# A change to a kernel

A Trainium2 kernel in Tile. Each change is traced through the code before it is run; then its result is given, and at the end why.

## The inputs

From the reference program:

~~~python
kernel_name = 'mk_conv_preact_d2_conv_nhwc128_6dbc7b'
~~~

The reference program's inputs, by name, type and shape:

~~~text
x: float32 [1, 256, 256, 128]
L0_conv_mask: float32 [1, 256, 256]
L0_conv_gamma: float32 [128]
L0_conv_beta: float32 [128]
L0_conv_Wq: float32 [128, 256]
L0_conv_Wk: float32 [128, 256]
L0_conv_Wv: float32 [128, 256]
L0_conv_Wb: float32 [128, 4]
L0_conv_Wu: float32 [128, 256]
L0_conv_bu: float32 [256]
L0_conv_Wo: float32 [256, 128]
L0_conv_bo: float32 [128]
L1_conv_w_in: float32 [512, 128]
L1_conv_conv_w: float32 [256, 1, 3, 3]
L1_conv_conv_b: float32 [256]
L1_conv_x_proj_w: float32 [4, 40, 256]
L1_conv_dt_w: float32 [4, 256, 8]
L1_conv_dt_b: float32 [4, 256]
L1_conv_A_logs: float32 [1024, 16]
L1_conv_Ds: float32 [1024]
L1_conv_ln_w: float32 [256]
L1_conv_ln_b: float32 [256]
L1_conv_w_out: float32 [128, 256]
~~~

## The kernel

This version passes the check below. Parts that the changes do not touch are left out, as marked.

~~~python
from contextlib import ExitStack
import concourse.bass as bass
import concourse.tile as tile
from concourse import mybir
from concourse.masks import make_identity
from concourse._compat import with_exitstack
F32 = mybir.dt.float32
BF16 = mybir.dt.bfloat16
AF = mybir.ActivationFunctionType
ALU = mybir.AluOpType
AX = mybir.AxisListType
PSUM = bass.MemoryType.PSUM
DRAM = bass.MemoryType.DRAM
P = 128
S = 256
NT = S * S
D = 128
G = 32
H = 4
C = 64
DI = 256
NS = 16
R = 8
K = 4
T = 512
NCHUNK = NT // T
RB = 8
RS = 16
def rsqrt(nc, out, v, eps, neg_half):
    nc.gpsimd.tensor_scalar(out, v, eps, None, ALU.add)
    nc.gpsimd.tensor_tensor(out, out, neg_half.to_broadcast(list(out.shape)), ALU.pow)
def group_norm_finish(nc, pool, psum, stats, nblk, ones, neg_half):
    agg = pool.tile([P, G, 2], F32, name="gn_agg")
    for g in range(G):
        nc.vector.bn_aggr(agg[:, g, :], stats[:, g, :, :].rearrange("p b s -> p (b s)"))
    mean = pool.tile([P, G], F32, name="gn_mean")
    ps = psum.tile([P, G], F32, name="gn_ps", tag="gn_ps")
    nc.tensor.matmul(ps, ones, agg[:, :, 0], start=True, stop=True)
    nc.vector.tensor_copy(mean, ps)
    var = pool.tile([P, G], F32, name="gn_var")
# ... lines 41 to 43 left out
    ps2 = psum.tile([P, G], F32, name="gn_ps2", tag="gn_ps")
    nc.tensor.matmul(ps2, ones, var, start=True, stop=True)
    rstd = pool.tile([P, G], F32, name="gn_rstd")
    nc.vector.tensor_copy(rstd, ps2)
    rsqrt(nc, rstd, rstd, 1e-5, neg_half)
    m_row = pool.tile([P, G, D // G], F32, name="gn_m_row")
    r_row = pool.tile([P, G, D // G], F32, name="gn_r_row")
# ... lines 51 to 53 left out
@with_exitstack
def attention_and_scan_kernel(
    ctx: ExitStack,
    tc: tile.TileContext,
# ... lines 58 to 72 left out
    x_projT,
    dt_wT,
    dt_b,
    A_logs,
    Ds,
    ln_w,
# ... lines 79 to 81 left out
):
    nc = tc.nc
    dram = ctx.enter_context(tc.tile_pool(name="dram", bufs=1, space=DRAM))
    xT_d = dram.tile([D, NT], F32, name="xT_d")
    pb_d = dram.tile([H, NT], F32, name="pb_d")
    x2_d = dram.tile([NT, D], F32, name="x2_d")
    xc_d = dram.tile([NT, DI], F32, name="xc_d")
    z_d = dram.tile([DI, NT], F32, name="z_d")
    y_d = {k: dram.tile([NT, DI], F32, name=f"y{k}_d") for k in (0, 1, 3)}
    const = ctx.enter_context(tc.tile_pool(name="const", bufs=1))
    ident = const.tile([P, P], F32, name="ident")
    make_identity(nc, ident)
    ones = const.tile([P, P], F32, name="ones")
    nc.vector.memset(ones, 1.0 / P)
    neg_half = const.tile([P, 1], F32, name="neg_half")
    nc.vector.memset(neg_half, -0.5)
    front = ExitStack()
    stats2 = front.enter_context(tc.tile_pool(name="gn2", bufs=1)).tile(
# ... lines 100 to 102 left out
    J = 64
    NBA = NT // (P * J)
    gn1 = layer0.enter_context(tc.tile_pool(name="gn1", bufs=1))
    with tc.tile_pool(name="gx", bufs=3) as gx, tc.tile_pool(
        name="gps", bufs=1, space=PSUM
    ) as gps:
        stats1 = gx.tile([P, G, NBA, 6], F32, name="stats1", bufs=1)
        for b in range(NBA):
            xt = gx.tile([P, J, D], F32, name="xt")
            nc.sync.dma_start(
                xt, x[b * P * J : (b + 1) * P * J, :].rearrange("(p j) c -> p j c", p=P)
            )
            for g in range(G):
                nc.vector.bn_stats(stats1[:, g, b, :], xt[:, :, 4 * g : 4 * g + 4])
        m1, r1 = group_norm_finish(nc, gn1, gps, stats1, NBA, ones, neg_half)
    wl0 = layer0.enter_context(tc.tile_pool(name="wl0", bufs=1))
    wq_s = wl0.tile([D, H * C], F32, name="wq_s")
    wk_s = wl0.tile([D, H * C], F32, name="wk_s")
    wv_s = wl0.tile([D, H * C], F32, name="wv_s")
    wu_s = wl0.tile([D, H * C], F32, name="wu_s")
    wb_s = wl0.tile([D, H], F32, name="wb_s")
    wo_s = wl0.tile([P, 2, D], F32, name="wo_s")
    bo_s = wl0.tile([P, D], F32, name="bo_s")
    bu_s = wl0.tile([P, 2], F32, name="bu_s")
    gamma_s = wl0.tile([D, 1], F32, name="gamma_s")
    beta_s = wl0.tile([D, 1], F32, name="beta_s")
    for t, src in (
        (wb_s, Wb),
        (gamma_s, gamma),
        (beta_s, beta),
        (wq_s, Wq),
        (wk_s, Wk),
# ... lines 135 to 141 left out
    NSL = 2 * RB
    BT = RB * S
    with tc.tile_pool(name="ln", bufs=3) as ln, tc.tile_pool(
        name="lnps", bufs=3, space=PSUM
    ) as lnps:
        for b in range(S // RB):
            xb = ln.tile([P, NSL, D], F32, name="xb")
# ... lines 149 to 151 left out
            xg = ln.tile([P, NSL, D], F32, name="xg")
# ... lines 153 to 158 left out
            st = ln.tile([P, NSL, 6], F32, name="st")
            mv = ln.tile([P, NSL, 2], F32, name="mv")
# ... lines 161 to 164 left out
            rs = ln.tile([P, NSL], F32, name="rs")
# ... lines 166 to 175 left out
            xT = ln.tile([D, BT], F32, name="xT")
            pb = ln.tile([H, BT], F32, name="pb")
            for q in range(NSL // 4):
                tp = lnps.tile([D, 512], F32, name="tp")
# ... lines 180 to 187 left out
                pp = lnps.tile([H, 512], F32, name="pp")
# ... lines 189 to 192 left out
    with tc.tile_pool(name="abias", bufs=1) as ab:
        bias = ab.tile([P, 2, H, S], F32, name="bias")
# ... lines 195 to 199 left out
        mnat = ab.tile([P, 2, S], F32, name="mnat")
        nc.sync.dma_start(mnat, mask.rearrange("(t q) v -> q t v", q=P))
        maskT = ab.tile([P, 2, S], F32, name="maskT")
        with tc.tile_pool(name="mps", bufs=1, space=PSUM) as mps:
            mt = mps.tile([P, 2, S], F32, name="mt")
# ... lines 205 to 212 left out
        mb = ab.tile([P, 2, S], F32, name="mb")
# ... lines 214 to 216 left out
        with tc.tile_pool(name="ablk", bufs=2) as blk, tc.tile_pool(
            name="arow", bufs=2
        ) as row, tc.tile_pool(name="aps", bufs=2, space=PSUM) as aps:
            for b in range(S // RB):
                xT = blk.tile([D, BT], F32, name="xTa")
                nc.sync.dma_start(xT, xT_d[:, b * BT : (b + 1) * BT])
                xres = blk.tile([P, NSL, D], F32, name="xres")
# ... lines 224 to 226 left out
                x2 = blk.tile([P, NSL, D], F32, name="x2")
                fu = blk.tile([P, 2, BT], F32, name="fu")
                for q in range(BT // 512):
                    cols = slice(q * 512, (q + 1) * 512)
                    for w in range(2):
                        pj = aps.tile([P, 512], F32, name="pj", tag="pj")
# ... lines 233 to 238 left out
                for q in range(BT // 512):
                    cols = slice(q * 512, (q + 1) * 512)
                    qT = row.tile([P, 2, 512], F32, name="qT")
                    kT = row.tile([P, 2, 512], F32, name="kT")
                    vt = row.tile([P, 4, H * C], F32, name="vt")
                    for w in range(2):
                        pj = aps.tile([P, 512], F32, name="pjq", tag="pj")
# ... lines 246 to 249 left out
                        pj = aps.tile([P, 512], F32, name="pjk", tag="pj")
# ... lines 251 to 254 left out
                    for w in range(2):
                        pj = aps.tile([P, 2, H * C], F32, name="pjv", tag="pj")
# ... lines 257 to 262 left out
                    for rr in range(2):
                        r = 2 * q + rr
                        c0 = rr * S
                        mx = row.tile([P, H, 2], F32, name="mx")
                        sm = row.tile([P, H, 2], F32, name="sm")
                        at = row.tile([P, H, 2, S], F32, name="at")
                        for h in range(H):
                            hp = (h % 2) * C
                            sc = aps.tile([P, 2, S], F32, name="sc")
# ... lines 272 to 298 left out
                        av = aps.tile([P, 2, S], F32, name="av", tag="av")
                        for h in range(H):
                            hp = (h % 2) * C
                            tp = aps.tile([P, 2, S], F32, name="atp")
# ... lines 303 to 309 left out
                            aT = row.tile([P, 2, S], F32, name="aT", bufs=3)
# ... lines 311 to 322 left out
                        gt = row.tile([P, 2, S], F32, name="gt")
                        nc.vector.tensor_mul(gt, av, fu[:, :, r * S : (r + 1) * S])
                        wo = aps.tile([P, 2, D], F32, name="wo", tag="av")
# ... lines 326 to 334 left out
                        ob = row.tile([P, 2, D], F32, name="ob")
# ... lines 336 to 353 left out
    with tc.tile_pool(name="cw", bufs=1) as cw, tc.tile_pool(name="cs", bufs=2) as cs:
        win_s = cw.tile([D, 2 * DI], F32, name="win_s")
        nc.scalar.dma_start(win_s, w_inT)
        cw_s = cw.tile([P, 2, 9], F32, name="cw_s")
        nc.scalar.dma_start(cw_s, conv_w)
        cb_s = cw.tile([P, 2], F32, name="cb_s")
        nc.scalar.dma_start(cb_s, conv_b)
        diag = cw.tile([P, 2, 9, P], F32, name="diag")
# ... lines 362 to 366 left out
        m_col = cw.tile([P, 1], F32, name="m_col")
        r_col = cw.tile([P, 1], F32, name="r_col")
        with tc.tile_pool(name="g2", bufs=1) as g2, tc.tile_pool(
            name="g2ps", bufs=1, space=PSUM
        ) as g2ps:
            m2, r2 = group_norm_finish(nc, g2, g2ps, stats2, S // RB, ones, neg_half)
            for col, src in ((m_col, m2), (r_col, r2)):
                tp = g2ps.tile([P, P], F32, name="g2t", tag="g2t")
                nc.tensor.transpose(tp, src, ident)
                nc.vector.tensor_copy(col, tp[:, 0:1])
        cps = tc.tile_pool(name="cps", bufs=2, space=PSUM)
        cp = cps.__enter__()
        W = S + 2
        prev = None
        for i in range(S // RS):
            xi = cs.tile([P, 2, RS + 2, W], F32, name="xi")
# ... lines 383 to 394 left out
            while r < last:
# ... lines 396 to 398 left out
                xb = cs.tile([P, 4, D], F32, name="xbd", bufs=4)
# ... lines 400 to 402 left out
                tp = cp.tile([P, 512], F32, name="tpd", tag="tr")
                for j in range(2 * nr):
                    nc.tensor.transpose(tp[:, j * P : (j + 1) * P], xb[:, j, :], ident)
                xn = cs.tile([P, 512], F32, name="xn")
# ... lines 407 to 410 left out
                for h in range(2):
                    pj = cp.tile([P, 512], F32, name="pxi", tag="pj")
# ... lines 413 to 419 left out
                zt = cs.tile([P, 2, 512], F32, name="zt")
                for h in range(2):
                    pj = cp.tile([P, 512], F32, name="pz", tag="pj")
# ... lines 423 to 434 left out
            for q in range(RS // 2):
                xct = cs.tile([P, 4, DI], F32, name="xct")
                for h in range(2):
                    pc = cp.tile([P, 2, S], F32, name="pc", tag="pc")
                    for t in range(9):
                        dy, dx = divmod(t, 3)
                        nc.tensor.matmul(
                            pc,
                            diag[:, h, t, :],
# ... lines 444 to 447 left out
                    xcs = cs.tile([P, 512], F32, name="xcs")
                    nc.scalar.activation(
                        xcs,
                        pc.rearrange("p r w -> p (r w)"),
                        AF.Silu,
                        bias=cb_s[:, h : h + 1],
                    )
                    pt = cp.tile([P, 4, P], F32, name="pt", tag="pt")
                    for j in range(4):
                        nc.tensor.transpose(pt[:, j, :], xcs[:, j * P : (j + 1) * P], ident)
                    nc.vector.tensor_copy(xct[:, :, h * P : (h + 1) * P], pt)
                t0 = (RS * i + 2 * q) * S
                nc.sync.dma_start(
                    xc_d[t0 : t0 + 512, :].rearrange("(j p) d -> p j d", p=P), xct
                )
        cps.__exit__(None, None, None)
    front.close()
    sw = ctx.enter_context(tc.tile_pool(name="sw", bufs=1))
    xw_s = sw.tile([P, K, 2, P], F32, name="xw_s")
    nc.vector.memset(xw_s, 0.0)
    xw_in = sw.tile([P, K, 2, R + 2 * NS], F32, name="xw_in")
    nc.scalar.dma_start(xw_in, x_projT)
    for c0 in (0, 64, 96):
        nc.vector.tensor_copy(xw_s[:, :, :, c0 : c0 + 2 * NS], xw_in[:, :, :, R:])
    nc.vector.tensor_copy(xw_s[:, :, :, 32 : 32 + R], xw_in[:, :, :, :R])
    dtw_s = sw.tile([32 + R, K, DI], F32, name="dtw_s")
    nc.scalar.dma_start(dtw_s[32 : 32 + R], dt_wT)
    dtb_s = sw.tile([P, K, 2], F32, name="dtb_s")
    nc.scalar.dma_start(dtb_s, dt_b)
    A_s = sw.tile([P, K, 2, NS], F32, name="A_s")
    nc.scalar.dma_start(A_s, A_logs)
    nc.scalar.activation(A_s, A_s, AF.Exp)
    nc.vector.tensor_scalar(A_s, A_s, -1.0, None, ALU.mult)
    D_s = sw.tile([P, K, 2], F32, name="D_s")
    nc.scalar.dma_start(D_s, Ds)
    lnw_s = sw.tile([P, 2], F32, name="lnw_s")
    nc.scalar.dma_start(lnw_s, ln_w)
    lnb_s = sw.tile([P, 2], F32, name="lnb_s")
    nc.scalar.dma_start(lnb_s, ln_b)
    wout_s = sw.tile([P, 2, D], F32, name="wout_s")
    nc.scalar.dma_start(wout_s, w_outT)
    sel1 = sw.tile([P, 32], F32, name="sel1")
    nc.vector.tensor_add(sel1, ident[:, 0:32], ident[:, 64:96])
    nc.vector.tensor_add(sel1, sel1, ident[:, 96:128])
    sel = sw.tile([P, 32, P], BF16, name="sel")
    nc.vector.tensor_copy(sel, sel1.unsqueeze(2).to_broadcast([P, 32, P]))
    hst = sw.tile([P, 2, NS], F32, name="hst")
    io = ctx.enter_context(tc.tile_pool(name="io", bufs=2))
    wk = ctx.enter_context(tc.tile_pool(name="wk", bufs=3))
    sps = ctx.enter_context(tc.tile_pool(name="sps", bufs=2, space=PSUM))
    def tokens(ap, k, a):
        if k % 2 == 0:
            return ap[a : a + T, :].rearrange("(j p) d -> p j d", p=P)
        w0 = a // S
        return ap.rearrange("(i p w) d -> p w i d", p=P, w=S)[:, w0 : w0 + T // S, :, :]
    def prepare(k, a):
        rev = k >= 2
        xt = io.tile([P, 4, DI], F32, name="xtok")
        if k % 2 == 0:
            nc.sync.dma_start(xt, tokens(xc_d, k, a))
        else:
            for w in range(T // S):
                nc.sync.dma_start(xt[:, 2 * w : 2 * w + 2, :], tokens(xc_d, k, a)[:, w, :, :])
        xs = io.tile([P, 2, T], F32, name="xs")
        for h in range(2):
            tp = sps.tile([P, T], F32, name="tps", tag="mm")
            for j in range(4):
                nc.tensor.transpose(
                    tp[:, j * P : (j + 1) * P], xt[:, j, h * P : (h + 1) * P], ident
                )
            nc.scalar.copy(xs[:, h, ::-1] if rev else xs[:, h, :], tp)
        pd = sps.tile([P, T], F32, name="pd", tag="mm")
        for h in range(2):
            nc.tensor.matmul(pd, xw_s[:, k, h, :], xs[:, h, :], start=(h == 0), stop=(h == 1))
        bc = io.tile([P, T], BF16, name="bc")
        rem = io.tile([P, T], F32, name="rem")
        dtr = io.tile([32 + R, T], F32, name="dtr")
        nc.scalar.copy(dtr[32 : 32 + R, :], pd[32 : 32 + R, :])
        nc.scalar.copy(bc, pd)
        nc.vector.tensor_sub(rem[64:128, :], pd[64:128, :], bc[64:128, :])
        nc.scalar.copy(bc[64:128, :], rem[64:128, :])
        nc.vector.tensor_sub(bc[96:128, :], rem[96:128, :], bc[96:128, :])
        e = io.tile([P, 2, T], F32, name="e")
        delta = io.tile([P, 2, T], F32, name="delta")
        for h in range(2):
            pv = sps.tile([P, T], F32, name="pv", tag="mm")
            nc.tensor.matmul(
                pv,
                dtw_s[32 : 32 + R, k, h * P : (h + 1) * P],
                dtr[32 : 32 + R, :],
                start=True,
                stop=True,
            )
            nc.scalar.activation(e[:, h, :], pv, AF.Abs, bias=dtb_s[:, k, h : h + 1])
            nc.vector.tensor_scalar(
                delta[:, h, :], pv, dtb_s[:, k, h : h + 1], 0.0, ALU.add, ALU.max
            )
        nc.scalar.activation(e, e, AF.Exp, scale=-1.0)
        lg = io.tile([P, 2, T], F32, name="lg")
        nc.scalar.activation(lg, e, AF.Ln, bias=1.0)
        u = io.tile([P, 2, T], F32, name="u")
        nc.vector.tensor_scalar(u, e, 1.0, 1.0, ALU.add, ALU.subtract)
        nc.gpsimd.tensor_tensor(e, e, u, ALU.subtract)
        nc.gpsimd.tensor_tensor(lg, lg, e, ALU.add)
        nc.vector.tensor_add(delta, delta, lg)
        du = io.tile([P, 2, T], F32, name="du")
        nc.gpsimd.tensor_tensor(du, delta, xs, ALU.mult)
        return xs, bc, delta, du
    def recur(k, a, prepared, between):
        rev = k >= 2
        xs, bc, delta, du = prepared
        yp = [sps.tile([P, T], F32, name=f"yp{h}", bufs=1) for h in range(2)]
        for n in range(NS):
            if n in between:
                between[n]()
            bb = sps.tile([P, T], F32, name="bb", tag="bc", bufs=4)
            nc.tensor.matmul(bb, sel[:, n, :], bc, start=True, stop=True)
            cb = sps.tile([P, T], F32, name="cb", tag="bc", bufs=4)
            nc.tensor.matmul(cb, sel[:, NS + n, :], bc, start=True, stop=True)
            cc = wk.tile([P, T], F32, name="cc")
            nc.scalar.copy(cc, cb)
            dA = wk.tile([P, 2, T], F32, name="dA")
            for h in range(2):
                nc.scalar.activation(
                    dA[:, h, :], delta[:, h, :], AF.Exp, scale=A_s[:, k, h, n : n + 1]
                )
            bx = wk.tile([P, 2, T], F32, name="bx")
            nc.vector.tensor_tensor(
                bx, du, bb.unsqueeze(1).to_broadcast([P, 2, T]), ALU.mult
            )
            hs = wk.tile([P, 2, T], F32, name="hs")
            for h in range(2):
                nc.vector.tensor_tensor_scan(
                    hs[:, h, :], dA[:, h, :], bx[:, h, :], hst[:, h, n : n + 1], ALU.mult, ALU.add
                )
            nc.gpsimd.tensor_copy(hst[:, :, n : n + 1], hs[:, :, T - 1 : T])
            hc = wk.tile([P, 2, T], F32, name="hc")
            nc.gpsimd.tensor_tensor(
                hc, hs, cc.unsqueeze(1).to_broadcast([P, 2, T]), ALU.mult
            )
            for h in range(2):
                nc.tensor.matmul(
                    yp[h], ident, hc[:, h, :], start=(n == 0), stop=(n == NS - 1)
                )
        yo = io.tile([P, 2, T], F32, name="yo")
        for h in range(2):
            nc.vector.scalar_tensor_tensor(
                yo[:, h, ::-1] if rev else yo[:, h, :],
                xs[:, h, :],
                D_s[:, k, h : h + 1],
                yp[h],
                ALU.mult,
                ALU.add,
            )
        return yo
    def store(k, a, yo):
        yt = io.tile([P, 4, DI], F32, name="yt")
        if k == 2:
            ya, yb, yc = (io.tile([P, 4, DI], F32, name=f"yl{i}", bufs=1) for i in (0, 1, 3))
            for t, i in ((ya, 0), (yb, 1), (yc, 3)):
                nc.sync.dma_start(t, tokens(y_d[i], 0, a))
        for g in range(2):
            tp = sps.tile([P, 2, DI], F32, name="tpy", tag="mm")
            for j in range(2):
                for h in range(2):
                    nc.tensor.transpose(
                        tp[:, j, h * P : (h + 1) * P],
                        yo[:, h, (2 * g + j) * P : (2 * g + j + 1) * P],
                        ident,
                    )
            if k == 2:
                nc.vector.tensor_add(
                    yt[:, 2 * g : 2 * g + 2, :], tp, ya[:, 2 * g : 2 * g + 2, :]
                )
            else:
                nc.scalar.copy(yt[:, 2 * g : 2 * g + 2, :], tp)
        if k == 0:
            nc.sync.dma_start(tokens(y_d[k], k, a), yt)
        elif k != 2:
            for w in range(T // S):
                nc.sync.dma_start(tokens(y_d[k], k, a)[:, w, :, :], yt[:, 2 * w : 2 * w + 2, :])
        else:
            nc.gpsimd.tensor_tensor(yb, yb, yc, ALU.add)
            nc.gpsimd.tensor_tensor(yt, yt, yb, ALU.add)
            finish_chunk(a, yt)
    def finish_chunk(a, yt):
        st = io.tile([P, 4, 6], F32, name="yst")
        mv = io.tile([P, 4, 2], F32, name="ymv")
        for j in range(4):
            nc.vector.bn_stats(st[:, j, :], yt[:, j, :])
        for j in range(4):
            nc.vector.bn_aggr(mv[:, j, :], st[:, j, :])
        rs = io.tile([P, 4], F32, name="yrs")
        rsqrt(nc, rs, mv[:, :, 1], 1e-5, neg_half)
        for j in range(4):
            nc.vector.tensor_scalar(
                yt[:, j, :],
                yt[:, j, :],
                mv[:, j, 0:1],
                rs[:, j : j + 1],
                ALU.subtract,
                ALU.mult,
            )
        zt = io.tile([P, 2, T], F32, name="zl")
        nc.sync.dma_start(zt, z_d[:, a : a + T].rearrange("(h p) t -> p h t", p=P))
        xr = io.tile([P, 4, D], F32, name="xr")
        nc.sync.dma_start(xr, x2_d[a : a + T, :].rearrange("(j p) c -> p j c", p=P))
        gz = io.tile([P, 2, T], F32, name="gz", bufs=1)
        for h in range(2):
            tp = sps.tile([P, T], F32, name="tpz", tag="mm")
            for j in range(4):
                nc.tensor.transpose(
                    tp[:, j * P : (j + 1) * P], yt[:, j, h * P : (h + 1) * P], ident
                )
            nc.scalar.activation(
                gz[:, h, :], tp, AF.Identity, bias=lnb_s[:, h : h + 1], scale=lnw_s[:, h : h + 1]
            )
        nc.gpsimd.tensor_tensor(gz, gz, zt, ALU.mult)
        po = sps.tile([P, 4, D], F32, name="po", tag="mm")
        for j in range(4):
            for h in range(2):
                nc.tensor.matmul(
                    po[:, j, :],
                    gz[:, h, j * P : (j + 1) * P],
                    wout_s[:, h, :],
                    start=(h == 0),
                    stop=(h == 1),
                )
        nc.vector.tensor_add(xr, po, xr)
        nc.sync.dma_start(out[a : a + T, :].rearrange("(j p) c -> p j c", p=P), xr)
    steps = [
        (k, (NCHUNK - 1 - c if k >= 2 else c) * T) for k in (0, 1, 3, 2) for c in range(NCHUNK)
    ]
    prepared = {0: prepare(*steps[0])}
    scanned = {}
    for i, (k, a) in enumerate(steps):
        between = {}
        if i > 0:
            between[2] = lambda: store(*steps[i - 1], scanned.pop(i - 1))
        if i + 1 < len(steps):
            between[6] = lambda: prepared.update({i + 1: prepare(*steps[i + 1])})
        if i % NCHUNK == 0:
            nc.vector.memset(hst, 0.0)
        scanned[i] = recur(k, a, prepared.pop(i), between)
    store(*steps[-1], scanned.pop(len(steps) - 1))
def kernel(**inputs):
    import numpy as _np
    import concourse.bacc as _bacc
    import concourse.tile as _tile
    from concourse import mybir as _mybir
    from concourse.bass_utils import run_bass_kernel_spmd as _run
    def a0(name):
        return _np.asarray(inputs["L0_conv_" + name])
    def a1(name):
        return _np.asarray(inputs["L1_conv_" + name])
    def cols(v, n):
        return v.reshape((n, P) + v.shape[1:]).swapaxes(0, 1)
    ins = {
        "x": _np.asarray(inputs["x"]).reshape(NT, D),
        "mask": a0("mask").reshape(S, S),
        "gamma": a0("gamma").reshape(D, 1),
        "beta": a0("beta").reshape(D, 1),
        "Wq": a0("Wq"),
        "Wk": a0("Wk"),
        "Wv": a0("Wv"),
        "Wb": a0("Wb"),
        "Wu": a0("Wu"),
        "bu": cols(a0("bu"), 2),
        "Wo": a0("Wo"),
        "bo": a0("bo"),
        "w_inT": a1("w_in").T,
        "conv_w": cols(a1("conv_w").reshape(DI, 9), 2),
        "conv_b": cols(a1("conv_b"), 2),
        "x_projT": a1("x_proj_w").reshape(K, R + 2 * NS, 2, P).transpose(3, 0, 2, 1),
        "dt_wT": a1("dt_w").transpose(2, 0, 1),
        "dt_b": a1("dt_b").reshape(K, 2, P).transpose(2, 0, 1),
        "A_logs": a1("A_logs").reshape(K, 2, P, NS).transpose(2, 0, 1, 3),
        "Ds": a1("Ds").reshape(K, 2, P).transpose(2, 0, 1),
        "ln_w": cols(a1("ln_w"), 2),
        "ln_b": cols(a1("ln_b"), 2),
        "w_outT": cols(a1("w_out").T, 2),
    }
    nc = _bacc.Bacc("TRN2", target_bir_lowering=False, num_devices=1)
    arrays, args = {}, []
    for name, a in ins.items():
        a = _np.ascontiguousarray(a)
        arrays[f"in_{name}_dram"] = a
        args.append(
            nc.dram_tensor(
                f"in_{name}_dram", a.shape, _mybir.dt.from_np(a.dtype), kind="ExternalInput"
            ).ap()
        )
    args.append(nc.dram_tensor("out_0_dram", (NT, D), F32, kind="ExternalOutput").ap())
    with _tile.TileContext(nc) as tc:
        attention_and_scan_kernel(tc, *args)
    r = _run(nc, [arrays], core_ids=[0])
    return r.results[0]["out_0_dram"].reshape(1, S, S, D)
~~~

## The check

Each version is built for the chip and then run in the instruction-level simulator with its race detector on. The run must end, and the outputs must be finite and agree with the reference within bounds. A version can fail by a data race, a semaphore race, a deadlock, NaN or inf, wrong values, a read of memory that it has not written, or a refusal by the build. The simulator fills memory that was never written with NaN and refuses most reads of bytes that still belong to an earlier tile. Tile gives a tile its slot at its first write; tiles of one tag take their slots in the order in which the code first writes them, while other ready work may be reordered; a deadlock over slots is found when the kernel is built.

## Change 1, to the kernel above

~~~diff
--- before.py
+++ after.py
@@ -87,7 +87,7 @@
     x2_d = dram.tile([NT, D], F32, name="x2_d")
     xc_d = dram.tile([NT, DI], F32, name="xc_d")
     z_d = dram.tile([DI, NT], F32, name="z_d")
-    y_d = {k: dram.tile([NT, DI], F32, name=f"y{k}_d") for k in (0, 1, 3)}
+    y_d = {k: dram.tile([NT, DI], F32, name=f"y{k}_d") for k in (1, 2, 3)}
     const = ctx.enter_context(tc.tile_pool(name="const", bufs=1))
     ident = const.tile([P, P], F32, name="ident")
     make_identity(nc, ident)
@@ -462,20 +462,22 @@
                 )
         cps.__exit__(None, None, None)
     front.close()
+    NG = DI // 32
+    NI = 4
     sw = ctx.enter_context(tc.tile_pool(name="sw", bufs=1))
-    xw_s = sw.tile([P, K, 2, P], F32, name="xw_s")
-    nc.vector.memset(xw_s, 0.0)
     xw_in = sw.tile([P, K, 2, R + 2 * NS], F32, name="xw_in")
     nc.scalar.dma_start(xw_in, x_projT)
-    for c0 in (0, 64, 96):
-        nc.vector.tensor_copy(xw_s[:, :, :, c0 : c0 + 2 * NS], xw_in[:, :, :, R:])
-    nc.vector.tensor_copy(xw_s[:, :, :, 32 : 32 + R], xw_in[:, :, :, :R])
-    dtw_s = sw.tile([32 + R, K, DI], F32, name="dtw_s")
-    nc.scalar.dma_start(dtw_s[32 : 32 + R], dt_wT)
+    dtw_s = sw.tile([R, K, DI], F32, name="dtw_s")
+    nc.scalar.dma_start(dtw_s, dt_wT)
     dtb_s = sw.tile([P, K, 2], F32, name="dtb_s")
     nc.scalar.dma_start(dtb_s, dt_b)
-    A_s = sw.tile([P, K, 2, NS], F32, name="A_s")
-    nc.scalar.dma_start(A_s, A_logs)
+    A_s = sw.tile([P, K, 2, 4, NI], F32, name="A_s")
+    for j in range(4):
+        for q in range(4):
+            nc.sync.dma_start(
+                A_s[32 * j : 32 * j + 32, :, :, q, :],
+                A_logs[32 * q : 32 * q + 32, :, :, NI * j : NI * j + NI],
+            )
     nc.scalar.activation(A_s, A_s, AF.Exp)
     nc.vector.tensor_scalar(A_s, A_s, -1.0, None, ALU.mult)
     D_s = sw.tile([P, K, 2], F32, name="D_s")
@@ -486,28 +488,62 @@
     nc.scalar.dma_start(lnb_s, ln_b)
     wout_s = sw.tile([P, 2, D], F32, name="wout_s")
     nc.scalar.dma_start(wout_s, w_outT)
-    sel1 = sw.tile([P, 32], F32, name="sel1")
-    nc.vector.tensor_add(sel1, ident[:, 0:32], ident[:, 64:96])
-    nc.vector.tensor_add(sel1, sel1, ident[:, 96:128])
-    sel = sw.tile([P, 32, P], BF16, name="sel")
-    nc.vector.tensor_copy(sel, sel1.unsqueeze(2).to_broadcast([P, 32, P]))
-    hst = sw.tile([P, 2, NS], F32, name="hst")
+    gather = sw.tile([P, 32], F32, name="gather")
+    nc.vector.tensor_add(gather, ident[:, 0:32], ident[:, 32:64])
+    nc.vector.tensor_add(gather, gather, ident[:, 64:96])
+    nc.vector.tensor_add(gather, gather, ident[:, 96:128])
+    spread = sw.tile([P, 4, 4, 32], F32, name="spread")
+    for q in range(4):
+        nc.vector.tensor_copy(
+            spread[:, q],
+            ident[:, 32 * q : 32 * q + 32].unsqueeze(1).to_broadcast([P, 4, 32]),
+        )
+    hst = sw.tile([P, NG, NI], F32, name="hst")
+    kw = ctx.enter_context(tc.tile_pool(name="kw", bufs=2))
     io = ctx.enter_context(tc.tile_pool(name="io", bufs=2))
-    wk = ctx.enter_context(tc.tile_pool(name="wk", bufs=3))
+    wk = ctx.enter_context(tc.tile_pool(name="wk", bufs=2))
+    sd = ctx.enter_context(tc.tile_pool(name="sd", bufs=2, space=DRAM))
     sps = ctx.enter_context(tc.tile_pool(name="sps", bufs=2, space=PSUM))
+    ORDER = (2, 1, 3, 0)
+    steps = [(k, c * T) for k in ORDER for c in range(NCHUNK)]
     def tokens(ap, k, a):
+        if k >= 2:
+            a = NT - T - a
         if k % 2 == 0:
-            return ap[a : a + T, :].rearrange("(j p) d -> p j d", p=P)
+            return [ap[a : a + T, :].rearrange("(j p) d -> p j d", p=P)]
         w0 = a // S
-        return ap.rearrange("(i p w) d -> p w i d", p=P, w=S)[:, w0 : w0 + T // S, :, :]
-    def prepare(k, a):
-        rev = k >= 2
+        v = ap.rearrange("(i p w) d -> p w i d", p=P, w=S)
+        return [v[:, w, :, :] for w in range(w0, w0 + T // S)]
+    def weights(k):
+        wd = kw.tile([P, 2, DI], F32, name="wd")
+        for h in range(2):
+            tp = sps.tile([R, P], F32, name="tpw", tag="mm")
+            nc.tensor.transpose(tp, xw_in[:, k, h, :R], ident)
+            xd = kw.tile([R, P], F32, name="xd")
+            nc.scalar.copy(xd, tp)
+            pw = sps.tile([P, DI], F32, name="pw", tag="mm")
+            nc.tensor.matmul(pw, xd, dtw_s[:, k, :], start=True, stop=True)
+            nc.scalar.copy(wd[:, h, :], pw)
+        dg = kw.tile([P, 2, P], F32, name="dg")
+        for h in range(2):
+            nc.scalar.mul(dg[:, h, :], ident, D_s[:, k, h : h + 1])
+        return wd, dg
+    loaded, prepared, scanned, summed, mats = {}, {}, {}, {}, {}
+    def load(q):
+        k, a = steps[q]
         xt = io.tile([P, 4, DI], F32, name="xtok")
-        if k % 2 == 0:
-            nc.sync.dma_start(xt, tokens(xc_d, k, a))
-        else:
-            for w in range(T // S):
-                nc.sync.dma_start(xt[:, 2 * w : 2 * w + 2, :], tokens(xc_d, k, a)[:, w, :, :])
+        src = tokens(xc_d, k, a)
+        n = 4 // len(src)
+        for w, s in enumerate(src):
+            nc.sync.dma_start(xt[:, n * w : n * w + n, :], s)
+        loaded[q] = xt
+    def prepare(q):
+        k, a = steps[q]
+        if a == 0:
+            mats[k] = weights(k)
+            yield
+        wd, dg = mats[k]
+        xt = loaded.pop(q)
         xs = io.tile([P, 2, T], F32, name="xs")
         for h in range(2):
             tp = sps.tile([P, T], F32, name="tps", tag="mm")
@@ -515,181 +551,320 @@
                 nc.tensor.transpose(
                     tp[:, j * P : (j + 1) * P], xt[:, j, h * P : (h + 1) * P], ident
                 )
-            nc.scalar.copy(xs[:, h, ::-1] if rev else xs[:, h, :], tp)
-        pd = sps.tile([P, T], F32, name="pd", tag="mm")
+            nc.scalar.copy(xs[:, h, ::-1] if k >= 2 else xs[:, h, :], tp)
+            yield
+        pb = sps.tile([2 * NS, T], F32, name="pb", tag="mm")
         for h in range(2):
-            nc.tensor.matmul(pd, xw_s[:, k, h, :], xs[:, h, :], start=(h == 0), stop=(h == 1))
-        bc = io.tile([P, T], BF16, name="bc")
-        rem = io.tile([P, T], F32, name="rem")
-        dtr = io.tile([32 + R, T], F32, name="dtr")
-        nc.scalar.copy(dtr[32 : 32 + R, :], pd[32 : 32 + R, :])
-        nc.scalar.copy(bc, pd)
-        nc.vector.tensor_sub(rem[64:128, :], pd[64:128, :], bc[64:128, :])
-        nc.scalar.copy(bc[64:128, :], rem[64:128, :])
-        nc.vector.tensor_sub(bc[96:128, :], rem[96:128, :], bc[96:128, :])
-        e = io.tile([P, 2, T], F32, name="e")
-        delta = io.tile([P, 2, T], F32, name="delta")
+            nc.tensor.matmul(
+                pb, xw_in[:, k, h, R:], xs[:, h, :], start=(h == 0), stop=(h == 1)
+            )
+        bc = io.tile([2 * NS, T], F32, name="bc", bufs=1)
+        nc.scalar.copy(bc, pb)
+        bc_d = sd.tile([2 * NS, T], F32, name="bc_d")
+        nc.sync.dma_start(bc_d, bc)
+        yield
+        e = io.tile([P, 2, T], F32, name="e", bufs=1)
+        delta = io.tile([P, 2, T], F32, name="delta", bufs=1)
         for h in range(2):
             pv = sps.tile([P, T], F32, name="pv", tag="mm")
-            nc.tensor.matmul(
-                pv,
-                dtw_s[32 : 32 + R, k, h * P : (h + 1) * P],
-                dtr[32 : 32 + R, :],
-                start=True,
-                stop=True,
-            )
+            for g in range(2):
+                nc.tensor.matmul(
+                    pv,
+                    wd[:, g, h * P : (h + 1) * P],
+                    xs[:, g, :],
+                    start=(g == 0),
+                    stop=(g == 1),
+                )
             nc.scalar.activation(e[:, h, :], pv, AF.Abs, bias=dtb_s[:, k, h : h + 1])
-            nc.vector.tensor_scalar(
-                delta[:, h, :], pv, dtb_s[:, k, h : h + 1], 0.0, ALU.add, ALU.max
-            )
+            yield
+            nc.scalar.activation(delta[:, h, :], pv, AF.Relu, bias=dtb_s[:, k, h : h + 1])
+            yield
         nc.scalar.activation(e, e, AF.Exp, scale=-1.0)
-        lg = io.tile([P, 2, T], F32, name="lg")
+        B_r = io.tile([P, NI, T], F32, name="B_r")
+        C_r = io.tile([P, NI, T], F32, name="C_r")
+        for m, t in enumerate((B_r, C_r)):
+            for j in range(4):
+                n = m * NS + NI * j
+                nc.sync.dma_start(
+                    t[32 * j : 32 * j + 32],
+                    bc_d[n : n + NI, :].unsqueeze(0).to_broadcast([32, NI, T]),
+                )
+        yield
+        du = io.tile([P, 2, T], F32, name="du")
+        nc.gpsimd.tensor_scalar(du, e, 1.0, 1.0, ALU.add, ALU.subtract)
+        lg = io.tile([P, 2, T], F32, name="lg", bufs=1)
         nc.scalar.activation(lg, e, AF.Ln, bias=1.0)
-        u = io.tile([P, 2, T], F32, name="u")
-        nc.vector.tensor_scalar(u, e, 1.0, 1.0, ALU.add, ALU.subtract)
-        nc.gpsimd.tensor_tensor(e, e, u, ALU.subtract)
+        yield
+        nc.gpsimd.tensor_tensor(e, e, du, ALU.subtract)
+        yield
         nc.gpsimd.tensor_tensor(lg, lg, e, ALU.add)
-        nc.vector.tensor_add(delta, delta, lg)
-        du = io.tile([P, 2, T], F32, name="du")
+        yield
+        nc.gpsimd.tensor_tensor(delta, delta, lg, ALU.add)
+        de_d = sd.tile([DI, T], F32, name="de_d")
+        nc.sync.dma_start(de_d.rearrange("(h p) t -> p h t", p=P), delta)
+        yield
         nc.gpsimd.tensor_tensor(du, delta, xs, ALU.mult)
-        return xs, bc, delta, du
-    def recur(k, a, prepared, between):
-        rev = k >= 2
-        xs, bc, delta, du = prepared
-        yp = [sps.tile([P, T], F32, name=f"yp{h}", bufs=1) for h in range(2)]
-        for n in range(NS):
-            if n in between:
-                between[n]()
-            bb = sps.tile([P, T], F32, name="bb", tag="bc", bufs=4)
-            nc.tensor.matmul(bb, sel[:, n, :], bc, start=True, stop=True)
-            cb = sps.tile([P, T], F32, name="cb", tag="bc", bufs=4)
-            nc.tensor.matmul(cb, sel[:, NS + n, :], bc, start=True, stop=True)
-            cc = wk.tile([P, T], F32, name="cc")
-            nc.scalar.copy(cc, cb)
-            dA = wk.tile([P, 2, T], F32, name="dA")
-            for h in range(2):
-                nc.scalar.activation(
-                    dA[:, h, :], delta[:, h, :], AF.Exp, scale=A_s[:, k, h, n : n + 1]
-                )
-            bx = wk.tile([P, 2, T], F32, name="bx")
-            nc.vector.tensor_tensor(
-                bx, du, bb.unsqueeze(1).to_broadcast([P, 2, T]), ALU.mult
-            )
-            hs = wk.tile([P, 2, T], F32, name="hs")
-            for h in range(2):
-                nc.vector.tensor_tensor_scan(
-                    hs[:, h, :], dA[:, h, :], bx[:, h, :], hst[:, h, n : n + 1], ALU.mult, ALU.add
-                )
-            nc.gpsimd.tensor_copy(hst[:, :, n : n + 1], hs[:, :, T - 1 : T])
-            hc = wk.tile([P, 2, T], F32, name="hc")
-            nc.gpsimd.tensor_tensor(
-                hc, hs, cc.unsqueeze(1).to_broadcast([P, 2, T]), ALU.mult
-            )
-            for h in range(2):
+        prepared[q] = xs, de_d, du, B_r, C_r, dg
+    def spread_delta(q, h):
+        de_d = prepared[q][1]
+        dr = io.tile([P, 4, T], F32, name="dr")
+        for j in range(4):
+            nc.sync.dma_start(
+                dr[32 * j : 32 * j + 32],
+                de_d[h * P : (h + 1) * P, :].rearrange("(q c) t -> c q t", c=32),
+            )
+        return dr
+    def spread_du(q, g):
+        ur = sps.tile([P, T], F32, name="ur")
+        nc.tensor.matmul(
+            ur,
+            spread[:, g % 4].rearrange("p j c -> p (j c)"),
+            prepared[q][2][:, g // 4, :],
+            start=True,
+            stop=True,
+        )
+        return ur
+    def times_B(q, ur):
+        bx = wk.tile([P, NI, T], F32, name="bx", bufs=2)
+        nc.vector.tensor_tensor(
+            bx, prepared[q][3], ur.unsqueeze(1).to_broadcast([P, NI, T]), ALU.mult
+        )
+        return bx
+    def sums(q, gs, hcs, yp):
+        xs, dg = prepared[q][0], prepared[q][5]
+        h = gs[0] // 4
+        if gs[0] % 4 == 0:
+            nc.tensor.matmul(yp, dg[:, h, :], xs[:, h, :], start=True, stop=True)
+        for i in range(NI):
+            for g, hc in zip(gs, hcs):
+                q0 = 32 * (g % 4)
                 nc.tensor.matmul(
-                    yp[h], ident, hc[:, h, :], start=(n == 0), stop=(n == NS - 1)
-                )
-        yo = io.tile([P, 2, T], F32, name="yo")
-        for h in range(2):
-            nc.vector.scalar_tensor_tensor(
-                yo[:, h, ::-1] if rev else yo[:, h, :],
-                xs[:, h, :],
-                D_s[:, k, h : h + 1],
-                yp[h],
-                ALU.mult,
-                ALU.add,
-            )
-        return yo
-    def store(k, a, yo):
-        yt = io.tile([P, 4, DI], F32, name="yt")
-        if k == 2:
-            ya, yb, yc = (io.tile([P, 4, DI], F32, name=f"yl{i}", bufs=1) for i in (0, 1, 3))
-            for t, i in ((ya, 0), (yb, 1), (yc, 3)):
-                nc.sync.dma_start(t, tokens(y_d[i], 0, a))
-        for g in range(2):
-            tp = sps.tile([P, 2, DI], F32, name="tpy", tag="mm")
-            for j in range(2):
-                for h in range(2):
-                    nc.tensor.transpose(
-                        tp[:, j, h * P : (h + 1) * P],
-                        yo[:, h, (2 * g + j) * P : (2 * g + j + 1) * P],
-                        ident,
-                    )
-            if k == 2:
-                nc.vector.tensor_add(
-                    yt[:, 2 * g : 2 * g + 2, :], tp, ya[:, 2 * g : 2 * g + 2, :]
-                )
+                    yp[q0 : q0 + 32, :],
+                    gather,
+                    hc[:, i, :],
+                    start=False,
+                    stop=True,
+                    skip_group_check=True,
+                )
+            if i == 1:
+                yield
+    def load_sum(q):
+        k, a = steps[q]
+        yl = io.tile([P, 4, DI], F32, name="yl")
+        src = tokens(y_d[ORDER[ORDER.index(k) - 1]], k, a)
+        n = 4 // len(src)
+        for w, s in enumerate(src):
+            nc.sync.dma_start(yl[:, n * w : n * w + n, :], s)
+        return yl
+    def add_sum(ps, yl, blocks):
+        if yl is not None:
+            nc.tensor.matmul(ps, ident, yl, start=True, stop=True, skip_group_check=True)
+        for o, yo in blocks:
+            if yl is None:
+                nc.tensor.transpose(o, yo, ident)
             else:
-                nc.scalar.copy(yt[:, 2 * g : 2 * g + 2, :], tp)
-        if k == 0:
-            nc.sync.dma_start(tokens(y_d[k], k, a), yt)
-        elif k != 2:
-            for w in range(T // S):
-                nc.sync.dma_start(tokens(y_d[k], k, a)[:, w, :, :], yt[:, 2 * w : 2 * w + 2, :])
-        else:
-            nc.gpsimd.tensor_tensor(yb, yb, yc, ALU.add)
-            nc.gpsimd.tensor_tensor(yt, yt, yb, ALU.add)
-            finish_chunk(a, yt)
-    def finish_chunk(a, yt):
-        st = io.tile([P, 4, 6], F32, name="yst")
-        mv = io.tile([P, 4, 2], F32, name="ymv")
-        for j in range(4):
-            nc.vector.bn_stats(st[:, j, :], yt[:, j, :])
-        for j in range(4):
-            nc.vector.bn_aggr(mv[:, j, :], st[:, j, :])
-        rs = io.tile([P, 4], F32, name="yrs")
-        rsqrt(nc, rs, mv[:, :, 1], 1e-5, neg_half)
-        for j in range(4):
-            nc.vector.tensor_scalar(
-                yt[:, j, :],
-                yt[:, j, :],
-                mv[:, j, 0:1],
-                rs[:, j : j + 1],
-                ALU.subtract,
-                ALU.mult,
-            )
-        zt = io.tile([P, 2, T], F32, name="zl")
+                nc.tensor.matmul(o, yo, ident, start=False, stop=True, skip_group_check=True)
+    def store(q, yo, h):
+        k, a = steps[q]
+        yt, yl = scanned[q], summed.get(q)
+        hs_ = slice(h * P, (h + 1) * P)
+        tp = sps.tile([P, 4, P], F32, name="tpy", tag="mm")
+        add_sum(
+            tp,
+            None if yl is None else yl[:, :, hs_],
+            [(tp[:, j, :], yo[:, j * P : (j + 1) * P]) for j in range(4)],
+        )
+        nc.scalar.copy(yt[:, :, hs_], tp)
+        yield
+        if h == 1:
+            dst = tokens(y_d[k], k, a)
+            n = 4 // len(dst)
+            for w, s in enumerate(dst):
+                nc.sync.dma_start(s, yt[:, n * w : n * w + n, :])
+            del scanned[q]
+            summed.pop(q, None)
+    def finish(q, yos):
+        a = steps[q][1]
+        zt = io.tile([P, 2, T], F32, name="zl", bufs=1)
         nc.sync.dma_start(zt, z_d[:, a : a + T].rearrange("(h p) t -> p h t", p=P))
         xr = io.tile([P, 4, D], F32, name="xr")
         nc.sync.dma_start(xr, x2_d[a : a + T, :].rearrange("(j p) c -> p j c", p=P))
+        st = io.tile([P, 4, 6], F32, name="yst")
+        mv = io.tile([P, 4, 2], F32, name="ymv")
+        yl = summed.pop(q)
+        yield
+        rs = io.tile([P, 4], F32, name="yrs")
+        nb = io.tile([P, 4], F32, name="ynb")
+        yn = io.tile([P, 4, DI], F32, name="yn", tag="yt")
+        for g in range(2):
+            ps = sps.tile([P, 2, DI], F32, name="ysum", tag="mm")
+            add_sum(
+                ps,
+                yl[:, 2 * g : 2 * g + 2, :],
+                [
+                    (ps[:, j, h * P : (h + 1) * P], yos[h][:, (2 * g + j) * P : (2 * g + j + 1) * P])
+                    for j in range(2)
+                    for h in range(2)
+                ],
+            )
+            js = slice(2 * g, 2 * g + 2)
+            for j in range(2):
+                nc.vector.bn_stats(st[:, 2 * g + j, :], ps[:, j, :])
+            for j in range(2):
+                nc.vector.bn_aggr(mv[:, 2 * g + j, :], st[:, 2 * g + j, :])
+            rsqrt(nc, rs[:, js], mv[:, js, 1], 1e-5, neg_half)
+            yield
+            nc.vector.scalar_tensor_tensor(
+                nb[:, js], mv[:, js, 0], -1.0, rs[:, js], ALU.mult, ALU.mult
+            )
+            for j in range(2):
+                c = 2 * g + j
+                nc.scalar.activation(
+                    yn[:, c, :],
+                    ps[:, j, :],
+                    AF.Identity,
+                    bias=nb[:, c : c + 1],
+                    scale=rs[:, c : c + 1],
+                )
+            yield
         gz = io.tile([P, 2, T], F32, name="gz", bufs=1)
         for h in range(2):
             tp = sps.tile([P, T], F32, name="tpz", tag="mm")
             for j in range(4):
                 nc.tensor.transpose(
-                    tp[:, j * P : (j + 1) * P], yt[:, j, h * P : (h + 1) * P], ident
+                    tp[:, j * P : (j + 1) * P], yn[:, j, h * P : (h + 1) * P], ident
                 )
             nc.scalar.activation(
                 gz[:, h, :], tp, AF.Identity, bias=lnb_s[:, h : h + 1], scale=lnw_s[:, h : h + 1]
             )
+            yield
         nc.gpsimd.tensor_tensor(gz, gz, zt, ALU.mult)
+        yield
         po = sps.tile([P, 4, D], F32, name="po", tag="mm")
+        nc.tensor.matmul(po, ident, xr, start=True, stop=True)
         for j in range(4):
             for h in range(2):
                 nc.tensor.matmul(
                     po[:, j, :],
                     gz[:, h, j * P : (j + 1) * P],
                     wout_s[:, h, :],
-                    start=(h == 0),
-                    stop=(h == 1),
-                )
-        nc.vector.tensor_add(xr, po, xr)
-        nc.sync.dma_start(out[a : a + T, :].rearrange("(j p) c -> p j c", p=P), xr)
-    steps = [
-        (k, (NCHUNK - 1 - c if k >= 2 else c) * T) for k in (0, 1, 3, 2) for c in range(NCHUNK)
-    ]
-    prepared = {0: prepare(*steps[0])}
-    scanned = {}
-    for i, (k, a) in enumerate(steps):
-        between = {}
-        if i > 0:
-            between[2] = lambda: store(*steps[i - 1], scanned.pop(i - 1))
-        if i + 1 < len(steps):
-            between[6] = lambda: prepared.update({i + 1: prepare(*steps[i + 1])})
-        if i % NCHUNK == 0:
-            nc.vector.memset(hst, 0.0)
-        scanned[i] = recur(k, a, prepared.pop(i), between)
-    store(*steps[-1], scanned.pop(len(steps) - 1))
+                    start=False,
+                    stop=True,
+                    skip_group_check=True,
+                )
+        yield
+        xo = io.tile([P, 4, D], F32, name="xo")
+        nc.scalar.copy(xo, po)
+        nc.sync.dma_start(out[a : a + T, :].rearrange("(j p) c -> p j c", p=P), xo)
+    def run(gen):
+        for _ in gen:
+            pass
+    NQ = len(steps)
+    load(0)
+    run(prepare(0))
+    load(1)
+    later = []
+    def piece():
+        while later:
+            try:
+                next(later[0])
+                return
+            except StopIteration:
+                later.pop(0)
+    drs = {(0, 0): spread_delta(0, 0)}
+    urs = {(0, 0): spread_du(0, 0)}
+    bxs = {(0, 0): times_B(0, urs.pop((0, 0)))}
+    summing = []
+    hcs, last, yps, yos = {}, None, {}, {}
+    def sum_part():
+        while summing:
+            try:
+                next(summing[0])
+                return
+            except StopIteration:
+                summing.pop(0)
+    def evacuate(q, h):
+        yo = wk.tile([P, T], F32, name="yo", bufs=4)
+        nc.scalar.copy(yo[:, ::-1] if steps[q][0] >= 2 else yo, yps.pop((q, h)))
+        yos[q, h] = yo
+        if steps[q][0] == ORDER[-1]:
+            if h == 1:
+                later.append(finish(q, [yos.pop((q, 0)), yos.pop((q, 1))]))
+                del prepared[q]
+        else:
+            if h == 0:
+                scanned[q] = io.tile([P, 4, DI], F32, name="yt")
+            later.append(store(q, yos.pop((q, h)), h))
+            if h == 1:
+                del prepared[q]
+    all_steps = [(q, g) for q in range(NQ) for g in range(NG)]
+    for s, (q, g) in enumerate(all_steps):
+        k, a = steps[q]
+        nxt = all_steps[s + 1] if s + 1 < len(all_steps) else None
+        if g == 0 and q + 1 < NQ:
+            later.append(prepare(q + 1))
+        if g == 0:
+            drs[q, 1] = spread_delta(q, 1)
+        if g == 5 and q + 2 < NQ:
+            load(q + 2)
+        if g == 5 and k != ORDER[0]:
+            while a == 0 and later:
+                piece()
+            summed[q] = load_sum(q)
+        if g == 7 and q + 1 < NQ:
+            while later:
+                piece()
+            drs[q + 1, 0] = spread_delta(q + 1, 0)
+        if nxt:
+            urs[nxt] = spread_du(*nxt)
+        dr = drs[q, g // 4][:, g % 4, :]
+        bx = bxs.pop((q, g))
+        hs = wk.tile([P, NI, T], F32, name="hs", bufs=2)
+        for i in range(NI):
+            dA = sps.tile([P, T], F32, name="dA", bufs=3)
+            nc.scalar.activation(
+                dA, dr, AF.Exp, scale=A_s[:, k, g // 4, g % 4, i : i + 1]
+            )
+            if i == 1 and last is not None:
+                (lq, lg), lhs = last
+                nc.scalar.copy(hst[:, lg, :], lhs[:, :, T - 1])
+            piece()
+            nc.vector.tensor_tensor_scan(
+                hs[:, i, :],
+                dA,
+                bx[:, i, :],
+                0.0 if a == 0 else hst[:, g, i : i + 1],
+                ALU.mult,
+                ALU.add,
+            )
+            if i == 1 and nxt:
+                bxs[nxt] = times_B(nxt[0], urs.pop(nxt))
+        if g % 4 == 3:
+            del drs[q, g // 4]
+        hc = wk.tile([P, NI, T], F32, name="hc", bufs=4)
+        nc.gpsimd.tensor_tensor(hc, hs, prepared[q][4], ALU.mult)
+        hcs[q, g] = hc
+        last = (q, g), hs
+        sum_part()
+        done = all_steps[s - 1] if s else None
+        if done and done[1] % 2 == 1:
+            dq, dgr = done
+            if dgr % 4 == 1:
+                yps[dq, dgr // 4] = sps.tile([P, T], F32, name="yp", bufs=1)
+            summing.append(
+                sums(dq, (dgr - 1, dgr), (hcs.pop((dq, dgr - 1)), hcs.pop((dq, dgr))), yps[dq, dgr // 4])
+            )
+            sum_part()
+        elif done and done[1] % 4 == 0 and s > 4:
+            dq, dgr = all_steps[s - 2]
+            evacuate(dq, dgr // 4)
+    q = NQ - 1
+    summing.append(sums(q, (6, 7), (hcs.pop((q, 6)), hcs.pop((q, 7))), yps[q, 1]))
+    while summing:
+        sum_part()
+    evacuate(q, 1)
+    while later:
+        piece()
 def kernel(**inputs):
     import numpy as _np
     import concourse.bacc as _bacc
~~~

### Trace

1. Hunks in order.
 - `y_d` now has keys (1, 2, 3).
 - `xw_s`, `sel` and `sel1` go. `dtw_s` becomes [8,4,256], `A_s` becomes [P,4,2,4,4], `hst` becomes [P,8,4], and `gather`, `spread`, pool `kw` and DRAM pool `sd` are new.
 - `tokens` returns a list and flips `a` for k>=2. `ORDER=(2,1,3,0)`.
 - `weights`, `load` and `prepare` are split into generators. B and C go through DRAM tile `bc_d`, delta through `de_d`.
 - `spread_delta`, `spread_du`, `times_B`, `sums`, `load_sum`, `add_sum`, `store` and `finish` are new or rewritten.
 - PSUM tags are `mm`, `ur`, `dA`, `yp`. The driver loops over (q, g) with `later` and `summing`.

2. Does PSUM fit? `mm` 2 + `ur` 2 + `dA` 3 + `yp` 1 = 8 banks. `cps` has exited and the front pools are closed. Each tile is at most 512 fp32, one bank. Exactly full.

3. Does SBUF fit? Bytes per partition, small tiles rounded to 32.
 - const: 512+512+32 = 1056.
 - sw: 1280+4096+32+512+32+32+32+1024+128+2048+128 = 9344.
 - kw: (2048+512+1024)×2 = 7168.
 - io: xtok 8192, xs 8192, bc 2048, e 4096, delta 4096, B_r 16384, C_r 16384, du 8192, lg 4096, dr 16384, yl 8192, zl 4096, xr 4096, yt/yn 8192, gz 4096, xo 4096, small statistics 384: 121216.
 - wk: bx 16384, hs 16384, hc 32768, yo 8192: 73728.
 - Sum 212512. The Trainium skill's SBUF page leaves 224−16 KiB, about 208 KiB. It fits with about 300 bytes to spare, so this place is tight.

4. Index layout. Partition 32j+c, index i must mean state 4j+i and channel 32(g%4)+c of half g//4. `A_s[32j.., :, :, q, :]` takes `A_logs[32q.., 4j:4j+4]`, and 16 DMAs cover every (j, q) before the Exp. `t[32j:32j+32]` takes `bc_d[n:n+NI]` with n = 4j or 16+4j, and `xw_in[:, k, h, R:]` gives B rows 0-15 and C rows 16-31. `dr` takes `"(q c) t -> c q t"` for each j. `spread[:, q]` repeats ident columns 32q..32q+31 four times, so `ur[32j+c]` = du channel 32q+c. `gather[p, c]` is 1 when p%32 == c, summing over j, and the loop over i sums the rest. All 16 states arrive.

5. PSUM written bits in `yp`. At gs[0]%4 == 0, `nc.tensor.matmul(yp, dg[:, h, :], xs[:, h, :], start=True...)` writes 128 partitions × 512 columns, so every bit is set. Each later `start=False` write to `yp[q0:q0+32]` adds. These are column tiles over the same 128 rows; the row-tile conflict in the skill's PSUM page does not arise. In `add_sum` with `yl`, and in `po`, the first matmul covers the whole bank likewise. Without `yl` only transposes run, into separate blocks.

6. The `yp` timetable. Step g=2: done is g=1, tile h=0, first half of sums(0,1). g=3: second half. g=4: first half of sums(2,3). g=5: second half, then done is g=4 and `evacuate(q,0)`. g=6: new `yp`, sums(4,5). g=7: second half. Next q, g=0: sums(6,7) first half; g=1: second half, then evacuate h=1 and `del prepared[q]`. At s=1, `s > 4` blocks a false evacuation. After the loop, sums(6,7) is drained, then `evacuate(q, 1)`. The single slot is always evacuated before the next first write.

7. Can a slot wait on a reader written later? `hc` has 4 slots: hc of g=4 takes g=0's, whose matmuls were written at steps 2 and 3. `dr`: (q+1,0) at g=7 takes (q,0), last read at g=3; (q+1,1) takes (q,1), last read in the preceding step. `hs`: step s takes s−2's slot, whose copy to `hst` was written at s−1, i=1. `bx` and `ur` are written one step ahead. `yo` has 4 slots: (q+1,0) takes (q−1,0), consumed before the drain at (q,7). Within `later` only the head generator runs, so the two `mm` slots and the single `e`, `delta`, `lg`, `gz` never interleave. No cycle found.

8. Is anything used before it exists? `prepare(q+1)` is drained at g=7 before `spread_delta(q+1,0)` and `spread_du(nxt)`. `load(q+2)` at g=5 precedes `prepare(q+2)` at the next g=0. `mats[k]` is made by `prepare` when a is 0; `dg` with 2 slots is replaced only two directions later. `summed[q]` is set at g=5 before `evacuate(q,0)`; `store` reads it lazily.

9. Carry: `hst[:, lg, :]` is written one step after each g and read eight steps later. For a == 0 the initial value is 0.0, so unwritten `hst` is never read: q=0 uses 0.0 and writes all eight g before q=1 reads them (g=7 is written at q=1, g=0).

10. Direction sums. k=2 stores `y_d[2]`, k=1 loads it and stores `y_d[1]`, k=3 loads that and stores `y_d[3]`, k=0 loads that. Is the last store written before the first load? `evacuate(q-1,1)` appends at g=1; at g=5 with a == 0 `while a == 0 and later: piece()` empties it before `load_sum`. Tile then orders the DRAM read after it. Flips: `tokens` mirrors `a`, `xs` and `yo` reverse within the chunk. Consistent.

11. Softplus: `du` first holds (e+1)−1, then e−du, lg plus that, delta plus lg, and `du` is overwritten by delta·xs. Relu on ACT replaces add/max. Same mathematics. `wd` folds dt_w into x_proj: K=8 operands `xd` [8,128] and `dtw_s[:, k, :]` [8,256] both start at partition 0.

12. Operand legality. The scan has one PSUM input, `dA`; `bx` is in SBUF. `times_B` has only `ur` in PSUM. In the changed lines GpSimd touches `hs`, `C_r`, `hc`, `e`, `lg`, `du`, `delta`, `xs`, `gz`, `zt`, `mv`, `rs` and `neg_half`, all in SBUF. ACT writes fp32 to PSUM, legal by the PSUM page. DMAs touch only SBUF and DRAM. The scalar 0.0 initial and `nc.scalar.mul` with a [P,1] scale are new forms; the Trainium skill does not give the builder's signature for the first, while ACT scale pointers are stated.

13. `finish`: `ps` is read by bn_stats and then by ACT after a yield; its next slot user is two allocations later. `nb` = −mean·rs gives the same normalisation. `yn` shares tag `yt`, whose last stores are written earlier in `later`.

14. Forecast: no fault follows from the printed lines. The riskiest access is the `start=False` accumulation into 32-partition slices of `yp`, closed by the full-width `dg` matmul with `start=True`. The SBUF margin is narrow, about 300 bytes. A pass is expected; the residual risk is a build refusal.

Verdict before the run: it passes the check (chance of passing: 82 in 100).

### Result

The version passed the check. It also gave the right result on a Trainium2 chip.

## Why change 1 passed

A near version was refused by the build:

~~~text
ValueError: I-37379: neuron-cc cannot compile the DMA traced at kernel.py:538. Its source access pattern on xc_d_60 is [[-256, 128], [-32768, 4], [1, 256]] ([step, count] in elements, after Bass reshaped it to match the other side), starting at element 16776960. Dim 0 has a step of -256, and only a later dim may step backwards through DRAM. Issue one DMA for each step of dim 0, or copy in forward order and reorder afterwards (a matmul with a flipped identity reverses the partitions of finite values).
  line 918, in kernel: r = _run(nc, [arrays], core_ids=[0])
~~~

From that version to this one:

~~~diff
--- before.py
+++ after.py
@@ -509,5 +509,5 @@
     def tokens(ap, k, a):
         if k >= 2:
-            ap = ap[::-1, :]
+            a = NT - T - a
         if k % 2 == 0:
             return [ap[a : a + T, :].rearrange("(j p) d -> p j d", p=P)]
@@ -552,5 +552,5 @@
                     tp[:, j * P : (j + 1) * P], xt[:, j, h * P : (h + 1) * P], ident
                 )
-            nc.scalar.copy(xs[:, h, :], tp)
+            nc.scalar.copy(xs[:, h, ::-1] if k >= 2 else xs[:, h, :], tp)
             yield
         pb = sps.tile([2 * NS, T], F32, name="pb", tag="mm")
@@ -786,5 +786,5 @@
     def evacuate(q, h):
         yo = wk.tile([P, T], F32, name="yo", bufs=4)
-        nc.scalar.copy(yo, yps.pop((q, h)))
+        nc.scalar.copy(yo[:, ::-1] if steps[q][0] >= 2 else yo, yps.pop((q, h)))
         yos[q, h] = yo
         if steps[q][0] == ORDER[-1]:
~~~

The place most likely to break is the walk through DRAM in directions 2 and 3, which run backwards over the tokens. The near version reversed the access itself with `ap = ap[::-1, :]`. Its first load, `load(0)` with k=2 and a=0, then starts at element 16776960 = 65535 × 256, the last row of `xc_d`, with dim 0 [-256, 128]. The message gives the deciding rule: only a later dim may step backwards through DRAM.

This version mirrors only the chunk start, `a = NT - T - a` (65024 for the first chunk), so every DRAM step of `tokens` is forward. Order is restored in the free dimension on chip: `xs[:, h, ::-1] if k >= 2` puts token NT−1−a−u at position u, and `yo[:, ::-1] if steps[q][0] >= 2` turns the result back before `store` writes forward rows and before the forward sums of `load_sum` are added. All three lines are needed together; either reversal without its partner would misorder tokens (not run). The column walk of k=3 in the near version would likely meet the same refusal (not run). The kernel before the change used the same free-dim reversal.

The trace in hindsight. The forecast was right. Step 10 decided it: "`tokens` mirrors `a`, `xs` and `yo` reverse within the chunk" names the lines that matter, though it tests them only for order, never for whether a backward DRAM step could be built. One detail is false: step 1 says that `weights` and `load` are split into generators, but both are plain functions without a `yield`; nothing later rests on it. The recount agrees: 2+2+3+1 = 8 banks, and 1056+9344+7168+121216+73728 = 212512 bytes, about 300 below about 212,800. The result settles the tight space of step 3 and the two new forms named in step 12, the 0.0 initial of the scan and `nc.scalar.mul` with a [P,1] scale: both build, and the chip gave the right result. The sum of step 3 also takes for granted that the pools entered in `layer0` (`gn1`, `wl0`) are closed before `sw` opens; the lines that would show it are left out.

To carry over. When a change makes a kernel process DRAM rows in reverse, write out the DMA's [step, count] list and check that dim 0 on the DRAM side steps forward; then check that a free-dimension reversal on chip restores the order on both load and store.
